# A change to a kernel

A Trainium2 kernel in raw Bass. Each change is traced through the code before it is run; then its result is given, and at the end why.

## The inputs

From the reference program:

~~~python
kernel_name = 'mk_xattn_ffn_d2_seqx_r8_5f6793'
~~~

The reference program's inputs, by name, type and shape:

~~~text
x: float32 [2, 256, 512]
ctx_4096: float32 [2, 512, 512]
mask_BxSxS2_ff0: float32 [2, 256, 512]
L0_xattn_x1_scale: float32 [1]
L0_xattn_x1_zp: float32 [1]
L0_xattn_x2_scale: float32 [1]
L0_xattn_x2_zp: float32 [1]
L0_ffn_w_gate: float32 [1376, 512]
L0_ffn_w_up: float32 [1376, 512]
L0_ffn_w_down: float32 [512, 1376]
L1_xattn_wq: float32 [512, 4096]
L1_xattn_wk: float32 [512, 1024]
L1_xattn_wv: float32 [512, 1024]
L1_xattn_wo: float32 [4096, 512]
L1_ffn_gate_w: float32 [1376, 512]
L1_ffn_up_w: float32 [1376, 512]
L1_ffn_down_w: float32 [512, 1376]
L1_ffn_gate_scale: float32 []
L1_ffn_up_scale: float32 []
L1_ffn_down_scale: float32 []
~~~

## The kernel

This version passes the check below. Parts that the changes do not touch are left out, as marked.

~~~python
from contextlib import ExitStack
import numpy as np
import concourse.bass as bass
from concourse import mybir
ALU = mybir.AluOpType
ACT = mybir.ActivationFunctionType
AX = mybir.AxisListType
F32 = mybir.dt.float32
F32R = mybir.dt.float32r
BF16 = mybir.dt.bfloat16
FP8 = mybir.dt.float8e4
U32 = mybir.dt.uint32
U16 = mybir.dt.uint16
I32 = mybir.dt.int32
P = 128
BATCH, SEQ, D, CTX = 2, 256, 512, 512
TOK = BATCH * SEQ
NT = TOK // P
KD = D // P
CTOK = BATCH * CTX
NCT = CTOK // P
NH, NKV, DH = 32, 8, 128
# ... lines 23 to 26 left out
NMX = 3 * NI
MXT = 4
NFULL = NMX // MXT
NCH = NFULL + 1
CH = MXT * D
# ... lines 32 to 49 stand in the diff
LIFT = 2.0 ** 22
FLOOR = 1.5 * 2.0 ** 20
HALF = 2 * D
NSLOT = 4
# ... lines 54 to 61 left out
        self.sem, self.n = sem, 0
# ... lines 63 to 65 left out
def after(eng, sem, value):
    if isinstance(value, int) and value <= 0:
        return
    eng.wait_ge(sem, value)
# ... lines 70 to 73 left out
def build(nc, x, ctx_rows, ctx_cols, mask, scalars, ident, rope_k, rope_q, mxw, mxw_last,
          wk, wv, wq, wo, gate_w, up_w, down_w, k_scr, v_scr, out):
    with ExitStack() as ctx:
        def sem(name):
            return ctx.enter_context(nc.semaphore(name))
        def sb(name, shape, dt, scope=ctx):
            return scope.enter_context(nc.sbuf_tensor(name, shape, dt))
        ps = ctx.enter_context(nc.psum_tensor("ps", [P, 8 * 512], F32))
        psb = ps[:].bitcast(BF16)
        def bank(n, cols=512):
            return ps[:, n * 512:n * 512 + cols]
        def query_bank(head):
            return bank(7 if isinstance(head, int) and head == 1 else 6)
        def project_bank(V, i):
            return bank(6 if isinstance(V, int) and V == NUNIT - 1 and i == 1 else 7)
        def bank16(n, cols):
            return psb[:, n * 1024:n * 1024 + cols]
        X = sb("X", [P, NT, D], F32)
        ropeK = sb("ropeK", [P, 2, CTX], F32)
# ... lines 93 to 96 left out
        sc = sb("sc", [P, 8], F32)
# ... lines 98 to 103 left out
        with ExitStack() as a:
            ctxT = sb("ctxT", [P, KD, CTOK], F32, a)
            wk_sb = sb("wk_sb", [P, 2, KD, DH], F32, a)
            k_st = sb("k_st", [P, NSLOT, CTX], F32, a)
            wv_sb = sb("wv_sb", [P, KD, NKV * DH], F32, a)
            v_st = sb("v_st", [P, NSLOT, 512], F32, a)
# ... lines 110 to 124 left out
            with ExitStack() as b:
                ctx_f = sb("ctx_f", [P, NCT, D], F32, b)
                q2 = sb("q2", [P, NCT, D], BF16, b)
# ... lines 128 to 133 stand in the diff
                f6 = sb("f6", [P, NT * D], FP8, b)
                f6c = sb("f6c", [P, NT * D], BF16, b)
                int_q = sb("int_q", [P, 2, IPAD], BF16, b)
                int_T = sb("int_T", [P, 2, IPAD], BF16, b)
        with ExitStack() as a:
            wo_sb = sb("wo_sb", [P, 2, 2, 2, D], F32R, a)
            ffn_raw = sb("ffn_raw", [P, 2, 3, D], F32, a)
            mask_sb = sb("mask_sb", [P, NT, CTX], F32, a)
            xt = sb("xt", [P, 2, KD, TOK], F32R, a)
            kr = sb("kr", [P, 2, CTX], F32, a)
            kr_swp = sb("kr_swp", [P, 2, CTX], F32, a)
            vr = sb("vr", [P, 2, 4, DH], F32, a)
            kt = sb("kt", [P, 2, 2, CTX], F32R, a)
# ... lines 147 to 155 left out
            prob = sb("prob", [P, NTILE, CTX], F32, a)
# ... lines 157 to 160 left out
        with ExitStack() as a:
            sb("skip_raw_mask", [P, 8 * D + 6 * D + NT * CTX], F32, a)
            xt_again = sb("xt_again", [P, 2, KD, TOK], F32R, a)
            fw = sb("fw", [P, 2, 3, 2, D], F32R, a)
            silu1 = sb("silu1", [P, 2, 512], F32, a)
# ... lines 166 to 172 stand in the diff
        wk_in = [sem(f"wk_in{i}") for i in range(2)]
        mx_in = [sem(f"mx_in{i}") for i in range(NRAW)]
# ... lines 175 to 179 left out
        q1_ready, q2_ready = sem("q1_ready"), sem("q2_ready")
# ... lines 181 to 188 left out
        mx_ready, mx_turned, mx_kept = sem("mx_ready"), sem("mx_turned"), sem("mx_kept")
        k_sums, k_cosed, k_swapped = sem("k_sums"), sem("k_cosed"), sem("k_swapped")
# ... lines 191 to 196 stand in the diff
        gu_sums, silu_ready, inter_ready = sem("gu_sums"), sem("silu_ready"), sem("inter_ready")
        intq_ready, intq_turned, intT_ready = sem("intq_ready"), sem("intq_turned"), sem("intT_ready")
# ... lines 199 to 218 left out
        g1_sums, u1_sums, silu1_ready, int1_ready = sem("g1_sums"), sem("u1_sums"), sem("silu1_ready"), sem("int1_ready")
        int1h_ready, int1_split = sem("int1h_ready"), sem("int1_split")
# ... lines 221 to 240 stand in the diff
                return keys_out(i, j)
            if kind == "v":
# ... lines 243 to 248 left out
        def _(sp):
            def mx_load(i):
                after(sp, mx_free, 2 * (i - NRAW + 1))
                if i == NFULL:
                    sp.dma_start(mx_raw[:, i % NRAW, 0:D], mxw_last).then_inc(mx_in[i % NRAW], 16)
                else:
                    sp.dma_start(mx_raw[:, i % NRAW], mxw[i]).then_inc(mx_in[i % NRAW], 16)
            def k_load(i):
# ... lines 257 to 263 stand in the diff
                seq = VALUES.index((i, n))
                sp.wait_ge(v_copied, seq + 1)
                sp.dma_start(v_scr[4 * n:4 * n + 4, :, i].rearrange("g p c -> p g c"),
                             v_st[:, seq % NSLOT].rearrange("p (g c) -> p g c", g=4)).then_inc(v_stored[seq % NSLOT], 16)
            def stores(units):
                for kind, i, j in units:
                    if kind == "k":
                        key_store(i, j)
                    else:
                        value_store(i, j)
            def ctxT_load(b):
                sp.dma_start(ctxT[:, :, b * CTX:(b + 1) * CTX], ctx_cols[:, b * CTX:(b + 1) * CTX].rearrange("(k p) c -> p k c", p=P)).then_inc(ctxT_in[b], 16)
# ... lines 276 to 309 stand in the diff
                    after(sp, wq_split, h - 1)
                    sp.dma_start(wq_raw[:, par], wq[bass.ds(h, 1)].rearrange("o p k c -> (o p) k c")).then_inc(wq_in[par], 16)
# ... lines 312 to 315 left out
            def keys_load(g, b):
                if within(g, NKV):
                    after(sp, k_split, 2 * (g - 1) + b + 1)
                    rows = k_scr[bass.ds(g, 1), b].rearrange("o p c -> (o p) c")
                    sp.dma_start(kr[:, b], rows).then_inc(kr_in[b], 16)
                    if not first_keys(g):
                        sp.dma_start(kr_swp[0:64, b], rows[64:128]).then_inc(kr_in[b], 16)
                        sp.dma_start(kr_swp[64:128, b], rows[0:64]).then_inc(kr_in[b], 16)
            def values_load(g, b):
                if within(g, NKV):
                    after(sp, v_split, 2 * (g - 1) + b + 1)
                    sp.dma_start(vr[:, b], v_scr[bass.ds(g, 1), :, 4 * b:4 * b + 4].rearrange("o p t c -> (o p) t c")).then_inc(vr_in[b], 16)
            def unit(U, u, g):
# ... lines 329 to 348 left out
            for i, b in LATE_KEYS[:4]:
                key_store(i, b)
            sp.wait_ge(ffn0_done, NT)
            for U in range(4):
                unit(U, U, 0)
# ... lines 354 to 360 stand in the diff
            for U in range(NUNIT - 4, NUNIT):
                unit(U, U % 4, NKV - 1)
# ... lines 363 to 380 left out
        def _(pe):
            mm = nc.tensor.matmul
            def take(unit):
                n = place[unit]
                if n >= len(ROTATE):
                    pe.wait_ge(*drained(rotation[n - len(ROTATE)]))
                return rotating(unit)
            def turn_quantised(turn):
                for h in range(2):
                    n = take(("q", turn, h))
                    for k in range(2):
                        for t in range(NT):
                            last = nc.tensor.transpose(bank16(n, HALF)[:, k * TOK + t * P:k * TOK + (t + 1) * P],
                                                       q1[:, t, (2 * h + k) * P:(2 * h + k + 1) * P], idb[:])
                    last.then_inc(q1_turned, 1)
            def attention0(b):
                pe.wait_ge(q2_ready, b + 1)
                n = take(("l", b, 0))
                for k in range(KD):
                    last = mm(bank(n), ones[:], q2[:, 4 * b + k], start=(k == 0), stop=(k == KD - 1))
                last.then_inc(l0_sums, 1)
                for t in range(2):
                    n = take(("l", b, t + 1))
                    for k in range(KD):
                        last = mm(bank(n), q1T[:, k, (2 * b + t) * P:(2 * b + t + 1) * P], q2[:, 4 * b + k], start=(k == 0), stop=(k == KD - 1))
                    last.then_inc(l0_sums, 1)
            def mx_turn(i, h):
                pe.wait_ge(mx_ready, i + 1)
                after(pe, mx_kept, 2 * i + h)
                for t in range(1 if i == NFULL else 2):
                    for k in range(KD):
                        lo = t * D + k * P
                        last = nc.tensor.transpose(bank16(0, HALF)[:, lo:lo + P],
                                                   mx_w[:, i % 2, h * HALF + lo:h * HALF + lo + P], idb[:])
                last.then_inc(mx_turned, 1)
            def key_part(i, b, n, parts):
                for k in parts:
                    last = mm(bank(n), wk_sb[:, i % 2, k], ctxT[:, k, b * CTX:(b + 1) * CTX], start=(k == 0), stop=(k == KD - 1))
# ... lines 419 to 425 left out
            def values(i, h, n):
# ... lines 427 to 430 left out
                for k in range(KD):
                    last = mm(bank(n), ctxT[:, k, i * P:(i + 1) * P], wv_sb[:, k, h * 512:(h + 1) * 512], start=(k == 0), stop=(k == KD - 1))
# ... lines 433 to 440 left out
            keys(0, 0, 0)
            for i in range(NFULL):
# ... lines 443 to 449 stand in the diff
                if i > 0:
                    mx_turn(i - 1, 1)
                if i == Q_AT:
                    pe.wait_ge(q1_ready, NT)
                    turn_quantised(0)
                if i == L0_AT - 1:
                    pe.wait_ge(q1T_ready, 2)
# ... lines 457 to 465 stand in the diff
            def gate_up(t):
                for c, (lo, hi) in enumerate(slices):
# ... lines 468 to 470 left out
                    for m in range(2):
                        for k in range(KD):
                            last = mm(bank(4 + 2 * (n % 2) + m, w).rearrange("p (t c) -> p t c", c=P), q1T[:, k, t * P:(t + 1) * P],
# ... lines 474 to 494 left out
            def down(t):
                pe.wait_ge(intT_ready, t + 1)
                if t == 1:
                    pe.wait_ge(*keys_out(*LATE_KEYS[0]))
                after(pe, ffn0_done, t - 1)
                for c in range(NI):
# ... lines 501 to 508 stand in the diff
            late_keys(0, range(2, 4))
            pe.wait_ge(mx_kept, 2 * NFULL + 1)
# ... lines 511 to 522 left out
            def turn_rows(turn, banks):
                for t in range(NT):
# ... lines 525 to 527 left out
                    for k in range(KD):
                        last = nc.tensor.transpose(bank(banks[k])[:, t * P:(t + 1) * P], xhat[:, t, k * P:(k + 1) * P], idf[:])
# ... lines 530 to 536 left out
            def score(U, u, j, g):
# ... lines 538 to 545 left out
                if isinstance(U, int) and n == 1:
                    pe.wait_ge(*keys_out(*LATE_KEYS[3]))
                cols = slice(b * SEQ + (j % 2) * P, b * SEQ + (j % 2) * P + P)
                three(bank(j % 2), [qt[:, pair, hh, s, cols] for s in range(2)], [kt[:, s, b] for s in range(2)],
                      True, True).then_inc(scores, 1)
            def turn_probs(U, u, j):
# ... lines 552 to 557 left out
                if isinstance(V, int) and n < 2:
                    pe.wait_ge(*keys_out(*LATE_KEYS[2 + 2 * n]))
# ... lines 560 to 576 left out
            def query(U, u, j):
# ... lines 578 to 585 left out
                for n in range(4 * j - 4, 4 * j):
                    k, l, r = steps[n]
                    if isinstance(H, int) and H == 0 and n == 0:
                        pe.wait_ge(*keys_out(*LATE_KEYS[1]))
# ... lines 590 to 611 left out
            def unit(U, u, g):
# ... lines 613 to 623 left out
            for U in range(-3, 4):
                unit(U, U % 4, U // 4)
            with pe.Fori(1, NKV - 1) as g:
                for u in range(4):
                    unit(4 * g + u, u, g)
            for U in range(NUNIT - 4, NUNIT + 3):
                unit(U, U % 4, U // 4)
            pe.wait_ge(proj_added, 2 * NUNIT)
            turn_rows(3, ROW_BANKS[1])
            def gate_up1(c, p):
                pe.wait_ge(fw_split, 2 * c + 1)
                after(pe, int1_ready, c - 1)
                for m, done in ((0, g1_sums), (1, u1_sums)):
                    for k in range(KD):
                        if isinstance(c, int) and c == 0 and m == 0:
                            pe.wait_ge(xtl_ready, KD + k + 1)
                        last = three(bank(2 * m + p), [fw[:, p, m, s, k * P:(k + 1) * P] for s in range(2)],
                                     [xt_again[:, s, k] for s in range(2)], k == 0, k == KD - 1)
                    last.then_inc(done, 1)
            def down1(c, p):
                pe.wait_ge(fw_split, 2 * c + 2)
                pe.wait_ge(int1_split, c + 1)
                for t in range(NT):
                    last = three(bank(4 + t), [int1s[:, p, s, t * P:(t + 1) * P] for s in range(2)],
# ... lines 648 to 661 left out
        def _(act):
            copy = nc.scalar.copy
            def keep_quantised(turn):
                for h in range(2):
                    act.wait_ge(q1_turned, 2 * turn + h + 1)
                    copy(q1T[:, 2 * h:2 * h + 2].rearrange("p k c -> p (k c)"), bank16(rotating(("q", turn, h)), HALF)).then_inc(q1T_ready, 1)
# ... lines 668 to 684 stand in the diff
                slot = seq % NSLOT
                after(act, v_stored[slot], 16 * (seq // NSLOT))
                copy(v_st[:, slot], bank(rotating(("v", i, h)))).then_inc(v_copied, 1)
            def mx_keep(i, h):
                n = 1 if i == NFULL else 2
                act.wait_ge(mx_turned, 2 * i + h + 1)
                copy(WT[:, MXT * i + 2 * h:MXT * i + 2 * h + n].rearrange("p t c -> p (t c)"), bank16(0, n * D)).then_inc(mx_kept, 1)
            def mx_lift(i, h):
                n = D if i == NFULL else HALF
# ... lines 694 to 697 left out
            def rows_scale():
                rows = xhat[:].rearrange("p t d -> p (t d)")
                act.wait_ge(ln_ready, NT)
                act.wait_ge(scal_step, 8)
                nc.scalar.activation(rows, rows, ACT.Identity, bias=sc[:, 1:2], scale=sx[:, 0:1]).then_inc(q1_scaled, 1)
                act.wait_ge(q1_scaled, 1)
                nc.scalar.activation(rows, rows, ACT.Identity, bias=sx[:, 6:7]).then_inc(q1_rounded, 1)
            def rows_keep():
                act.wait_ge(q1_clipped, 1)
                for t in range(NT):
# ... lines 708 to 720 stand in the diff
                kind, i, j = unit
                if kind == "k":
                    copy_keys(i, j)
# ... lines 724 to 746 stand in the diff
                copy_unit(STEPS[i][1][0])
# ... lines 748 to 760 stand in the diff
                    n = 3 * t + c
                    act.wait_ge(gu_sums, n + 1)
                    after(act, inter_ready, n - 1)
                    nc.scalar.activation(silu0[:, n % 2, 0:w], bank(4 + 2 * (n % 2), w), ACT.Silu).then_inc(silu_ready, 1)
            def keep_inter(t):
                act.wait_ge(intq_turned, t + 1)
                after(act, down_sums, t - 1)
                copy(int_T[:, t % 2], bank16(0, IPAD)).then_inc(intT_ready, 1)
            silu(0)
            mx_keep(NFULL - 1, 0)
            mx_keep(NFULL - 1, 1)
            silu(1)
            mx_keep(NFULL, 0)
# ... lines 774 to 781 left out
            def rows_high(turn, dst):
                for k in range(KD):
                    act.wait_ge(xh_turned, 4 * turn + k + 1)
                    copy(dst[:, 0, k], bank(ROW_BANKS[turn][k])).then_inc(xth_ready, 1)
            act.wait_ge(kr_in[0], 16)
            copy(kt[:, 0, 0], kr[:, 0]).then_inc(kh_ready, 1)
            act.wait_ge(kr_in[1], 16)
            copy(kt[:, 0, 1], kr[:, 1]).then_inc(kh_ready, 1)
            nc.scalar.activation(rsum[:, 0:1], sc[:, 0:1], ACT.Exp, scale=0.0)
            rows_high(0, xt)
            copy_keys(*LATE_KEYS[3])
            def exponent(U, u, j):
# ... lines 794 to 799 left out
                nc.scalar.activation(prob[:, j], bank(j % 2), ACT.Exp, bias=nmax[:, j:j + 1], scale=-1.0,
                                     accum_out=rsum[:, j:j + 1]).then_inc(exps, 1)
            def probs_high(U, u, j):
# ... lines 803 to 809 left out
                copy(pT[:, v % 2, 0, :, i * P:(i + 1) * P], bank(2 + i % 2).rearrange("p (k c) -> p k c", k=4)).then_inc(ph_ready, 1)
            def unit(U, u, g):
                for j in range(4):
                    if j == 0 and within(U + 2, NH):
# ... lines 814 to 817 left out
                        copy(q_swp[64:128], query_bank(H)[0:64]).then_inc(q_swapped, 1)
                        if isinstance(U, int) and U == 0:
                            copy_keys(*LATE_KEYS[4])
                    if j == 3 and within(U - 2, NUNIT):
# ... lines 822 to 824 left out
                        copy(oT[:, u % 2, 0], bank(4 + u % 2)).then_inc(oh_ready, 1)
                    probs_high(U, u, j)
                    exponent(U, u, j)
                    if j == 2 and within(U + 2, NH):
# ... lines 829 to 831 left out
                        copy(qt[:, par // 2, par % 2, 0], q_cos[:]).then_inc(qh_ready, 1)
                    if j == 1 and u == 3 and not first_keys(g + 1) and within(g + 1, NKV):
                        act.wait_ge(key_roped, 2 * g + 1)
                        after(act, scores, 4 * U)
                        copy(kt[:, 0, 0], kr[:, 0]).then_inc(kh_ready, 1)
                    if j == 1 and u == 0 and not first_keys(g) and within(g, NKV):
                        act.wait_ge(key_roped, 2 * g)
                        after(act, scores, 4 * U)
                        copy(kt[:, 0, 1], kr[:, 1]).then_inc(kh_ready, 1)
                    if j == 3 and u < 2 and within(g, NKV):
                        act.wait_ge(vr_in[u], 16 * (g + 1))
                        after(act, pv_sums, U - 1)
                        copy(vt[:, 0, u], vr[:, u]).then_inc(vh_ready, 1)
            for U in range(-3, 4):
                unit(U, U % 4, U // 4)
            with act.Fori(1, NKV - 1) as g:
                for u in range(4):
                    unit(4 * g + u, u, g)
            for U in range(NUNIT - 4, NUNIT + 3):
                unit(U, U % 4, U // 4)
            def silu_slice(c, p):
                act.wait_ge(g1_sums, c + 1)
                after(act, int1_ready, c - 1)
                nc.scalar.activation(silu1[:, p], bank(p), ACT.Silu, scale=sc[:, 4:5]).then_inc(silu1_ready, 1)
            def inter_high(c, p):
                act.wait_ge(int1_ready, c + 1)
                after(act, u1_sums, c + 1)
                copy(int1s[:, p, 0], int1[:, p]).then_inc(int1h_ready, 1)
# ... lines 860 to 868 left out
        def _(pool):
            tt = nc.gpsimd.tensor_tensor
# ... lines 871 to 873 left out
            def width(i):
                return D if i == NFULL else CH
            def scale_in(i):
                pool.wait_ge(mx_scale, i + 1)
                n, p = width(i), i % NRAW
                tt(blocks(mx_raw[:, p, 0:n]), blocks(mx_raw[:, p, 0:n]), over(mx_r[:, p, 0:n // BLK], n // BLK), ALU.mult).then_inc(mx_scaled, 1)
            def scale_out(i):
                pool.wait_ge(mx_rounded, i + 1)
                after(pool, mx_turned, 2 * (i - 1))
                n, p, e = width(i), i % 2, i % NRAW
                tt(blocks(mx_w[:, p, 0:n]), blocks(mx_q[:, p, 0:n]), over(mx_e[:, e, 0:n // BLK], n // BLK), ALU.mult).then_inc(mx_ready, 1)
# ... lines 885 to 905 stand in the diff
                fp6_out(int_q[:, t % 2], IPAD, t + 1, intq_ready)
            def split(high, low, raw, h_done, l_done, count):
                pool.sem_inc(pool_past_wait, 1)
                nc.gpsimd.tensor_scalar(high, raw, 1.0, 1.0, ALU.mult, ALU.mult).then_inc(h_done, 1)
                pool.wait_ge(h_done, count)
                tt(low, raw, high.bitcast(F32), ALU.subtract).then_inc(l_done, 1)
            def unit(U, u, g):
                for j in range(4):
                    V, v, i = (U, u, j - 1) if j else (U - 1, (u - 1) % 4, 3)
                    if within(V, NUNIT):
                        pool.wait_ge(inverse, 4 * V + i + 1)
                        pool.sem_inc(pool_past_wait, 1)
                        nc.gpsimd.tensor_scalar(prob[:, i], prob[:, i], rinv[:, i:i + 1], 1.0, ALU.mult, ALU.mult).then_inc(probs, 1)
                    if j == 0 and within(U + 2, NH):
                        pool.wait_ge(q_swapped, U + 3)
                        tt(q_swp[:].rearrange("p (b c) -> p b c", b=BATCH), q_swp[:].rearrange("p (b c) -> p b c", b=BATCH),
                           ropeQ[:, 1].unsqueeze(1).to_broadcast([P, BATCH, SEQ]), ALU.mult).then_inc(q_sined, 1)
# ... lines 923 to 928 left out
                    if j == 3 and u in (1, 2) and within(g + 1, NKV) and not first_keys(g + 1):
                        b = u - 1
                        pool.wait_ge(kr_in[b], 48 * g + 64)
                        tt(kr[:, b], kr[:, b], ropeK[:, 0], ALU.mult).then_inc(key_cosed, 1)
                        tt(kr_swp[:, b], kr_swp[:, b], ropeK[:, 1], ALU.mult).then_inc(key_sined, 1)
                    if j == 2 and within(U - 1, NH):
# ... lines 935 to 937 left out
                        if isinstance(H, int) and H == 0:
                            pool.wait_ge(k_sums, 2 * NKV)
# ... lines 940 to 945 left out
            for U in range(-3, 4):
                unit(U, U % 4, U // 4)
            with pool.Fori(1, NKV - 1) as g:
# ... lines 949 to 952 left out
            def split_gate_up(c, p, turn):
# ... lines 954 to 956 left out
                for m in range(2):
                    nc.gpsimd.tensor_scalar(fw[:, p, m, 0], ffn_raw[:, p, m], 1.0, 1.0, ALU.mult, ALU.mult).then_inc(fwh_ready, 1)
                pool.wait_ge(fwh_ready, 3 * c + 2)
                tt(fw[:, p, 0:2, 1], ffn_raw[:, p, 0:2], fw[:, p, 0:2, 0].bitcast(F32), ALU.subtract).then_inc(fw_split, 1)
            def split_down(c, p):
                after(pool, d1_sums, NT * (c - 1))
                pool.sem_inc(pool_past_wait, 1)
                nc.gpsimd.tensor_scalar(fw[:, p, 2, 0], ffn_raw[:, p, 2], 1.0, 1.0, ALU.mult, ALU.mult).then_inc(fwh_ready, 1)
                pool.wait_ge(fwh_ready, 3 * c + 3)
                tt(fw[:, p, 2, 1], ffn_raw[:, p, 2], fw[:, p, 2, 0].bitcast(F32), ALU.subtract).then_inc(fw_split, 1)
# ... lines 967 to 979 left out
        def _(dve):
            tt, ts, stt = nc.vector.tensor_tensor, nc.vector.tensor_scalar, nc.vector.scalar_tensor_tensor
# ... lines 982 to 987 left out
            def row_stats(t):
                ln.mark(nc.vector.bn_stats(stats[:, t], X[:, t]))
# ... lines 990 to 996 left out
            def standardise(lo, hi):
                dve.wait_ge(ln_step, ln.n)
                var, r, step = var_eps[:, lo:hi], rstd[:, lo:hi], newton[:, lo:hi]
                chain(ln, ts(var, meanvar[:, lo:hi, 1], 1e-5, None, ALU.add))
                chain(ln, ts(r.bitcast(I32), var.bitcast(I32), -0.5, float(0x5F3759DF), ALU.mult, ALU.add))
                for _ in range(3):
                    chain(ln, stt(step, r, -0.5, r, ALU.mult, ALU.mult))
                    chain(ln, tt(step, step, var, ALU.mult))
                    chain(ln, stt(r, step, 1.5, r, ALU.add, ALU.mult))
                for t in range(lo, hi):
                    ts(xhat[:, t], X[:, t], meanvar[:, t, 0:1], rstd[:, t:t + 1], ALU.subtract, ALU.mult).then_inc(ln_ready, 1)
            def layernorm():
                for t in range(NT):
                    row_stats(t)
                normalise(0, NT)
# ... lines 1012 to 1019 stand in the diff
                scal.mark(ts(sx[:, 2:3], sc[:, 1:2], -1.0, 128.0, ALU.mult, ALU.add))
                chain(scal, ts(sx[:, 3:4], sc[:, 3:4], -1.0, 128.0, ALU.mult, ALU.add))
                scal.mark(tt(sx[:, 4:5], sc[:, 0:1], sc[:, 2:3], ALU.mult))
# ... lines 1023 to 1028 stand in the diff
            def clip_context(b):
                dve.wait_ge(q2_rounded, b + 1)
                rows_b = rows(ctx_f[:, 4 * b:4 * b + 4])
                ts(rows_b, rows_b, ROUND, ROUND + 255.0, ALU.max, ALU.min).then_inc(q2_clipped, 1)
            def sum_rows():
                dve.wait_ge(q1_ready, NT)
                chain(quant, ts(rs1[:, 1], rs1[:, 0], sx[:, 3:4], None, ALU.mult))
            def attention0(b):
                dve.wait_ge(l0_sums, 3 * b + 1)
                ts(col[:], bank(rotating(("l", b, 0))), sx[:, 5:6], sx[:, 2:3], ALU.add, ALU.mult).then_inc(l0_read, 1)
                dve.wait_ge(l0_read, 3 * b + 1)
                for t in range(2):
                    dve.wait_ge(l0_sums, 3 * b + t + 2)
                    stt(xhat[:, 2 * b + t], bank(rotating(("l", b, t + 1))), rs1[:, 1, 2 * b + t:2 * b + t + 1], col[:], ALU.add, ALU.add).then_inc(l0_read, 1)
                dve.wait_ge(l0_read, 3 * b + 3)
                for t in range(2 * b, 2 * b + 2):
                    stt(X[:, t], xhat[:, t], sx[:, 4:5], X[:, t], ALU.mult, ALU.add).then_inc(l0_done, 1)
            def width(i):
                return D if i == NFULL else CH
            def mx_peaks(i):
                p, n = i % NRAW, width(i)
                dve.wait_ge(mx_in[p], 16 * (i // NRAW + 1))
                nc.vector.tensor_reduce(mx_amax[:, 0:n // BLK], blocks(mx_raw[:, p, 0:n]), AX.X, ALU.max, apply_absolute_value=True).then_inc(mxa_step, 1)
            def mx_exponents(i):
# ... lines 1053 to 1057 left out
                ts(mx_r[:, p, 0:m].bitcast(I32), mx_e[:, p, 0:m].bitcast(I32), -1.0, -(2.0 ** 24), ALU.mult, ALU.add).then_inc(mx_scale, 1)
            def mx_round(i, h):
                p, n = i % 2, D if i == NFULL else HALF
                v = mx_raw[:, i % NRAW, h * HALF:h * HALF + n]
                lo = LIFT_BANK[h] * 1024
                lifted = psb[:, lo:lo + 2 * n].rearrange("p (n h) -> p n h", h=2)[:, :, 1]
                dve.wait_ge(mx_lifted, 2 * i + h + 1)
                stt(v, lifted, FLOOR, v, ALU.max, ALU.add).then_inc(mx_added, 1)
                dve.wait_ge(mx_added, 2 * i + h + 1)
                after(dve, mx_ready, i - 1)
                stt(mx_q[:, p, h * HALF:h * HALF + n], lifted, FLOOR, v, ALU.max, ALU.subtract).then_inc(mx_free, 1)
            def mx_clip(i):
# ... lines 1070 to 1085 stand in the diff
                chain(f6s, ts(f6_amax[:, 0:m], f6_amax[:, 0:m], 2.0 ** -100, None, ALU.max))
                chain(f6s, ts(f6_amax[:, 0:m].bitcast(U32), f6_amax[:, 0:m].bitcast(U32), EXP_MASK, None, ALU.bitwise_and))
                chain(f6s, ts(f6_r[:, 0:m].bitcast(I32), f6_amax[:, 0:m].bitcast(I32), -1.0, float(0x7F000000), ALU.mult, ALU.add))
                chain(f6s, ts(f6_r[:, 0:m], f6_r[:, 0:m], 2.0 ** -4, None, ALU.mult))
                chain(f6s, tt(blocks(f6[:, 0:n]), blocks(src), over(f6_r[:, 0:m], m), ALU.mult, saturate=False))
            def fp6_clip(n, earlier):
                m = n // BLK
                for s, count in earlier:
# ... lines 1094 to 1111 stand in the diff
                    clip_rows()
                if i == 2:
                    sum_rows()
# ... lines 1115 to 1134 stand in the diff
                for c, (lo, hi) in enumerate(bounds):
                    n = 3 * t + c
                    dve.wait_ge(silu_ready, n + 1)
                    tt(int0[:, lo:hi], silu0[:, n % 2, 0:hi - lo], bank(5 + 2 * (n % 2), hi - lo), ALU.mult).then_inc(inter_ready, 1)
            def inter_quantise(t):
                dve.wait_ge(inter_ready, 3 * t + 3)
                fp6(int0[:], IPAD)
                fp6_clip(IPAD, [(q1_ready, NT + 1), (intq_ready, t)])
            def add_down(t):
                dve.wait_ge(down_sums, t + 1)
                tt(X[:, t], bank(2 + t % 2), X[:, t], ALU.add).then_inc(ffn0_done, 1)
# ... lines 1146 to 1162 left out
            def rows_low(turn, dst):
                for k in range(KD):
                    dve.wait_ge(xth_ready, 4 * turn + k + 1)
                    tt(dst[:, 1, k], bank(ROW_BANKS[turn][k]), dst[:, 0, k].bitcast(F32), ALU.subtract).then_inc(xtl_ready, 1)
            rows_low(0, xt)
            for b in range(BATCH):
                dve.wait_ge(kh_ready, b + 1)
                tt(kt[:, 1, b], kr[:, b], kt[:, 0, b].bitcast(F32), ALU.subtract).then_inc(k_split, 1)
            dve.wait_ge(mask_in, 16)
            def unit(U, u, g):
                for j in range(4):
                    if j % 2 == 1 and within(U - 3, NUNIT):
# ... lines 1175 to 1177 left out
                        tt(X[:, tile], project_bank(V, i), X[:, tile], ALU.add).then_inc(proj_added, 1)
# ... lines 1179 to 1182 left out
                    if j == 3 and within(U - 2, NUNIT):
                        dve.wait_ge(oh_ready, U - 1)
                        tt(oT[:, u % 2, 1], bank(4 + u % 2), oT[:, u % 2, 0].bitcast(F32), ALU.subtract).then_inc(o_split, 1)
# ... lines 1186 to 1201 left out
                    if j == 0 and within(U + 2, NH):
# ... lines 1203 to 1207 left out
                        tt(q_cos[:].rearrange("p (b c) -> p b c", b=BATCH), query_bank(H).rearrange("p (b c) -> p b c", b=BATCH),
                           ropeQ[:, 0].unsqueeze(1).to_broadcast([P, BATCH, SEQ]), ALU.mult).then_inc(q_cosed, 1)
# ... lines 1210 to 1214 left out
                    if j == 1 and within(U + 2, NH):
                        dve.wait_ge(q_sined, U + 3)
                        dve.wait_ge(q_cosed, U + 3)
                        tt(q_cos[:], q_cos[:], q_swp[:], ALU.add).then_inc(q_roped, 1)
                    if j == 2 and within(U + 2, NH):
                        par = (u + 2) % 4
                        dve.wait_ge(qh_ready, U + 3)
                        tt(qt[:, par // 2, par % 2, 1], q_cos[:], qt[:, par // 2, par % 2, 0].bitcast(F32), ALU.subtract).then_inc(q_split, 1)
                    if j == 2 and u in (3, 0) and not first_keys(g + 1 if u == 3 else g) and within(g + 1 if u == 3 else g, NKV):
                        b = 0 if u == 3 else 1
                        dve.wait_ge(kh_ready, 2 * (g + 1) + 1 if u == 3 else 2 * g + 2)
                        tt(kt[:, 1, b], kr[:, b], kt[:, 0, b].bitcast(F32), ALU.subtract).then_inc(k_split, 1)
                    if (u, j) in ((2, 2), (3, 0)) and within(g + 1, NKV) and not first_keys(g + 1):
# ... lines 1228 to 1230 left out
                        tt(kr[:, b], kr[:, b], kr_swp[:, b], ALU.add).then_inc(key_roped, 1)
                    if j == 0 and u in (1, 2) and within(g, NKV):
                        b = u - 1
                        dve.wait_ge(vh_ready, 2 * g + b + 1)
                        tt(vt[:, 1, b], vr[:, b], vt[:, 0, b].bitcast(F32), ALU.subtract).then_inc(v_split, 1)
# ... lines 1236 to 1242 left out
            def inter1(c, p):
                dve.wait_ge(silu1_ready, c + 1)
                dve.wait_ge(u1_sums, c + 1)
                stt(int1[:, p], bank(2 + p), sc[:, 5:6], silu1[:, p], ALU.mult, ALU.mult).then_inc(int1_ready, 1)
                dve.wait_ge(int1h_ready, c + 1)
                tt(int1s[:, p, 1], int1[:, p], int1s[:, p, 0].bitcast(F32), ALU.subtract).then_inc(int1_split, 1)
# ... lines 1249 to 1257 left out
            for t in range(NT):
                dve.wait_ge(d1_sums, NT * (NI - 1) + t + 1)
                stt(res[:, t], bank(4 + t), sc[:, 6:7], X[:, t], ALU.mult, ALU.add).then_inc(res_ready, 1)
# ... lines 1261 to 1266 left out
def kernel(x, ctx_4096, mask_BxSxS2_ff0, L0_xattn_x1_scale, L0_xattn_x1_zp, L0_xattn_x2_scale, L0_xattn_x2_zp,
# ... lines 1268 to 1308 left out
    k_scr = nc.dram_tensor("k_scr", (NKV, BATCH, P, CTX), F32, kind="Internal").ap()
# ... lines 1310 to 1314 left out
~~~

## The check

Each version is built for the chip and then run in the instruction-level simulator with its race detector on. The run must end, and the outputs must be finite and agree with the reference within bounds. A version can fail by a data race, a semaphore race, a deadlock, NaN or inf, wrong values, a read of memory that it has not written, or a refusal by the build. The simulator fills memory that was never written with NaN and refuses most reads of bytes that still belong to an earlier tile.

## Change 1, to the kernel above

~~~diff
--- before.py
+++ after.py
@@ -32,18 +32,18 @@
 ROW_BANKS = ([4, 5, 0, 7], [4, 5, 6, 7])
 STEPS = (
     ([("v", 0, 0), ("v", 1, 0), ("v", 2, 0), ("v", 3, 0)], [("k", 0, 1)]),
-    ([("v", 0, 1), ("v", 1, 1)], [("k", 1, 0)]),
-    ([("k", 1, 1), ("v", 2, 1)], [("k", 2, 0)]),
-    ([("v", 3, 1), ("k", 2, 1)], [("v", 4, 0)]),
-    ([("v", 4, 1), ("k", 3, 0)], [("k", 3, 1)]),
-    ([("v", 5, 0), ("v", 5, 1)], [("k", 4, 0)]),
-    ([("k", 4, 1), ("v", 6, 0)], [("v", 6, 1)]),
-    ([("v", 7, 0), ("v", 7, 1)], [("k", 5, 0)]),
+    ([("v", 0, 1), ("v", 1, 1), ("k", 1, 0)], [("k", 1, 1)]),
+    ([("v", 2, 1), ("k", 2, 0)], [("v", 3, 1)]),
+    ([("k", 2, 1), ("v", 4, 0)], [("v", 4, 1)]),
+    ([("k", 3, 0), ("k", 3, 1)], [("v", 5, 0)]),
+    ([("v", 5, 1), ("k", 4, 0)], [("k", 4, 1)]),
+    ([("v", 6, 0), ("v", 6, 1)], [("v", 7, 0)]),
+    ([("v", 7, 1)], [("k", 5, 0)]),
 )
 LATE_KEYS = ((5, 1), (6, 0), (6, 1), (7, 0), (7, 1))
 LATE_BANK = (3, 6, 2, 1, 3)
 VALUES = [unit[1:] for step in STEPS for part in step for unit in part if unit[0] == "v"]
-KEYS_AT = {1: 2, 3: 3, 4: 4, 5: 5}
+KEYS_AT = {1: 2, 2: 3, 4: 4, 5: 5}
 Q_AT, L0_AT = 1, 4
 EXP_MASK = 0x7F800000
 ROUND = 1.5 * 2.0 ** 23
@@ -128,6 +128,7 @@
             with ExitStack() as b:
                 sb("skip_ctx_f", [P, NCT, D], F32, b)
                 k_swp = sb("k_swp", [P, 2, CTX], F32, b)
+                k_own = sb("k_own", [P, 2, CTX], F32, b)
             with ExitStack() as b:
                 silu0 = sb("silu0", [P, 2, 512], F32, b)
                 int0 = sb("int0", [P, IPAD], F32, b)
@@ -166,7 +167,8 @@
             int1 = sb("int1", [P, 2, 512], F32, a)
             int1s = sb("int1s", [P, 2, 2, 512], F32R, a)
             res = sb("res", [P, NT, D], F32, a)
-        x_in, id_in, sc_in, ctx_in = sem("x_in"), sem("id_in"), sem("sc_in"), sem("ctx_in")
+        x_in, id_in, sc_in = sem("x_in"), sem("id_in"), sem("sc_in")
+        ctx_in = [sem(f"ctx_in{i}") for i in range(2)]
         ctxT_in = [sem(f"ctxT_in{i}") for i in range(2)]
         wv_in = [sem(f"wv_in{i}") for i in range(2)]
         rk_in = sem("rk_in")
@@ -191,6 +193,7 @@
         k_sined, k_roped, k_copied = sem("k_sined"), sem("k_roped"), sem("k_copied")
         key_cosed, key_sined, key_roped = sem("key_cosed"), sem("key_sined"), sem("key_roped")
         k_stored = [sem(f"k_stored{i}") for i in range(NSLOT)]
+        k0_stored = sem("k0_stored")
         v_sums, v_copied = sem("v_sums"), sem("v_copied")
         v_stored = [sem(f"v_stored{i}") for i in range(NSLOT)]
         f6_step, f6_clipped = sem("f6_step"), sem("f6_clipped")
@@ -221,20 +224,21 @@
         d1_sums, res_ready, stored = sem("d1_sums"), sem("res_ready"), sem("stored")
         rotation = []
         for i in range(NFULL):
-            rotation += STEPS[i][0] + STEPS[i][1]
+            rotation += STEPS[i][0]
+            if i == NFULL - 1:
+                rotation += [("q", 1, 0), ("q", 1, 1)]
+            rotation += STEPS[i][1]
             if i == Q_AT:
                 rotation += [("q", 0, 0), ("q", 0, 1)]
             if i == L0_AT - 1:
                 rotation += [("l", 0, 0), ("l", 0, 1), ("l", 0, 2)]
             if i == L0_AT:
                 rotation += [("l", 1, 0), ("l", 1, 1), ("l", 1, 2)]
-        rotation += [("q", 1, 0), ("q", 1, 1)]
         place = {unit: n for n, unit in enumerate(rotation)}
         def rotating(unit):
             return ROTATE[place[unit] % len(ROTATE)]
         def keys_out(i, b):
-            n = 2 * i + b
-            return (k_roped, n + 1) if i == 0 else (k_copied, n - 1)
+            return k_copied, 2 * i + b + 1
         def drained(unit):
             kind, i, j = unit
             if kind == "k":
@@ -257,7 +261,7 @@
                 after(sp, k_sums, 2 * (i - 1))
                 sp.dma_start(wk_sb[:, i % 2], wk[i]).then_inc(wk_in[i % 2], 16)
             def key_store(i, b):
-                slot = (2 * i + b) % NSLOT
+                slot = (2 * i + b - 2) % NSLOT
                 sp.wait_ge(*keys_out(i, b))
                 sp.dma_start(k_scr[i, b], k_st[:, slot]).then_inc(k_stored[slot], 16)
             def value_store(i, n):
@@ -276,34 +280,41 @@
             def wv_load(n):
                 sp.dma_start(wv_sb[:, :, n * 512:(n + 1) * 512],
                              wv[:, n * 512:(n + 1) * 512].rearrange("(k p) c -> p k c", p=P)).then_inc(wv_in[n], 16)
+            def ctx_load(b):
+                rows = slice(b * CTX, (b + 1) * CTX)
+                sp.dma_start(ctx_f[:, 4 * b:4 * b + 4], ctx_rows[rows, :].rearrange("(t p) d -> p t d", p=P)).then_inc(ctx_in[b], 16)
+            sp.dma_start(sc[:], scalars).then_inc(sc_in, 16)
             k_load(0)
             ctxT_load(0)
+            sp.dma_start(X[:], x.rearrange("(t p) d -> p t d", p=P)).then_inc(x_in, 16)
+            wv_load(0)
             mx_load(0)
-            sp.dma_start(X[:], x.rearrange("(t p) d -> p t d", p=P)).then_inc(x_in, 16)
-            sp.dma_start(sc[:], scalars).then_inc(sc_in, 16)
-            wv_load(0)
+            mx_load(1)
             sp.dma_start(idf[:], ident).then_inc(id_in, 16)
-            mx_load(1)
+            ctxT_load(1)
+            wv_load(1)
+            mx_load(2)
             sp.dma_start(ropeK[:], rope_k).then_inc(rk_in, 16)
-            ctxT_load(1)
-            mx_load(2)
-            wv_load(1)
             k_load(1)
-            key_store(0, 0)
+            ctx_load(0)
             stores(STEPS[0][0])
-            sp.dma_start(ctx_f[:], ctx_rows.rearrange("(t p) d -> p t d", p=P)).then_inc(ctx_in, 16)
             mx_load(NRAW)
-            stores(STEPS[0][1])
+            ctx_load(1)
             for i in range(1, NFULL):
                 if i in KEYS_AT:
                     k_load(KEYS_AT[i])
                 if i + NRAW <= NFULL:
                     mx_load(i + NRAW)
+                if i == 1:
+                    for b in range(2):
+                        sp.wait_ge(k_roped, b + 1)
+                        sp.dma_start(k_scr[0, b], k_own[:, b]).then_inc(k0_stored, 16)
                 stores(STEPS[i][0] + STEPS[i][1])
             k_load(6)
             sp.wait_ge(mx_turned, 2 * NFULL + 1)
+            sp.wait_ge(k0_stored, 32)
             for slot in range(NSLOT):
-                sp.wait_ge(k_stored[slot], 16 * ((11 - slot + NSLOT - 1) // NSLOT))
+                sp.wait_ge(k_stored[slot], 16 * ((9 - slot + NSLOT - 1) // NSLOT))
                 sp.wait_ge(v_stored[slot], 16 * 2 * NCT // NSLOT)
             def wq_load(h, par):
                 if within(h, NH):
@@ -354,7 +365,7 @@
                 if U == 0:
                     key_store(*LATE_KEYS[4])
             for slot in range(NSLOT):
-                sp.wait_ge(k_stored[slot], 16 * 2 * NKV // NSLOT)
+                sp.wait_ge(k_stored[slot], 16 * ((2 * NKV - 2 - slot + NSLOT - 1) // NSLOT))
             with sp.Fori(1, NKV - 1) as g:
                 for u in range(4):
                     unit(4 * g + u, u, g)
@@ -443,7 +454,10 @@
                 project_context(STEPS[i][0])
                 if i == 1:
                     pe.wait_ge(consts_ready, 2)
-                    pe.wait_ge(k_roped, 1)
+                    pe.wait_ge(*keys_out(0, 0))
+                if i == NFULL - 1:
+                    pe.wait_ge(q1_ready, NT + 1)
+                    turn_quantised(1)
                 if i > 0:
                     mx_turn(i - 1, 0)
                 project_context(STEPS[i][1])
@@ -457,9 +471,8 @@
                     attention0(0)
                 if i == L0_AT:
                     attention0(1)
-            pe.wait_ge(q1_ready, NT + 1)
-            turn_quantised(1)
             pe.wait_ge(q1T_ready, 4)
+            pe.wait_ge(*keys_out(5, 0))
             pe.wait_ge(mx_free, 2 * NFULL)
             pe.wait_ge(mx_kept, 12)
             slices = [(0, 4), (4, 8), (8, 11)]
@@ -501,8 +514,8 @@
                     last = mm(bank(2 + t % 2), int_T[:, t % 2, c * P:(c + 1) * P], WT[:, 2 * NI + c], start=(c == 0), stop=(c == NI - 1))
                 last.then_inc(down_sums, 1)
             gate_up(0)
+            mx_turn(NFULL - 1, 0)
             late_keys(0, range(0, 2))
-            mx_turn(NFULL - 1, 0)
             mx_turn(NFULL - 1, 1)
             gate_up(1)
             mx_turn(NFULL, 0)
@@ -668,17 +681,21 @@
             def key_bank(i, b):
                 if (i, b) in LATE_KEYS:
                     return LATE_BANK[LATE_KEYS.index((i, b))]
+                if (i, b) == (0, 0):
+                    return 0
                 return rotating(("k", i, b))
             def copy_keys(i, b):
                 act.wait_ge(k_sums, 2 * i + b + 1)
-                slot = (2 * i + b) % NSLOT
-                after(act, k_stored[slot], 16 * (i // 2))
+                seq = 2 * i + b - 2
+                slot = seq % NSLOT
+                after(act, k_stored[slot], 16 * (seq // NSLOT))
                 copy(k_st[:, slot], bank(key_bank(i, b))).then_inc(k_copied, 1)
             def swap(b):
                 act.wait_ge(k_sums, b + 1)
-                n = 0 if b == 0 else rotating(("k", 0, b))
+                n = key_bank(0, b)
                 copy(k_swp[0:64, b], ps[64:128, n * 512:(n + 1) * 512])
                 copy(k_swp[64:128, b], ps[0:64, n * 512:(n + 1) * 512]).then_inc(k_swapped, 1)
+                copy(k_own[:, b], bank(n)).then_inc(k_copied, 1)
             def copy_values(i, h):
                 seq = VALUES.index((i, h))
                 act.wait_ge(v_sums, seq + 1)
@@ -708,13 +725,14 @@
                     nc.scalar.activation(q1[:, t], xhat[:, t], ACT.Identity, bias=sx[:, 7:8], accum_out=rs1[:, 0, t:t + 1]).then_inc(q1_ready, 1)
             def context_scale(b):
                 rows = ctx_f[:, 4 * b:4 * b + 4].rearrange("p t d -> p (t d)")
-                if b == 0:
-                    act.wait_ge(ctx_in, 16)
+                act.wait_ge(ctx_in[b], 16)
                 nc.scalar.activation(rows, rows, ACT.Identity, bias=sc[:, 3:4], scale=sx[:, 1:2]).then_inc(q2_scaled, 1)
                 act.wait_ge(q2_scaled, b + 1)
                 nc.scalar.activation(rows, rows, ACT.Identity, bias=sx[:, 6:7]).then_inc(q2_rounded, 1)
             def context_keep(b):
                 act.wait_ge(q2_clipped, b + 1)
+                if b == 0:
+                    act.wait_ge(k0_stored, 32)
                 nc.scalar.activation(q2[:, 4 * b:4 * b + 4].rearrange("p t d -> p (t d)"), ctx_f[:, 4 * b:4 * b + 4].rearrange("p t d -> p (t d)"),
                                      ACT.Identity, bias=sx[:, 7:8]).then_inc(q2_ready, 1)
             def copy_unit(unit):
@@ -724,23 +742,29 @@
                 else:
                     copy_values(i, j)
             swap(0)
+            copy_values(0, 0)
+            copy_values(1, 0)
             mx_lift(0, 0)
             mx_lift(0, 1)
+            rows_scale()
+            copy_values(2, 0)
             act.wait_ge(id_in, 16)
             copy(idb[:], idf[:]).then_inc(consts_ready, 1)
-            copy_values(0, 0)
-            rows_scale()
-            copy_values(1, 0)
-            copy_values(2, 0)
             mx_lift(1, 0)
             copy_values(3, 0)
             mx_lift(1, 1)
+            swap(1)
             rows_keep()
-            swap(1)
             for i in range(1, NFULL):
                 copy_unit(STEPS[i][0][0])
                 mx_lift(i + 1, 0)
-                copy_unit(STEPS[i][0][1])
+                if i == 1:
+                    copy_unit(STEPS[i][0][1])
+                    context_scale(0)
+                for unit in STEPS[i][0][2 if i == 1 else 1:]:
+                    copy_unit(unit)
+                if i == NFULL - 1:
+                    keep_quantised(1)
                 if i + 1 < NFULL:
                     mx_lift(i + 1, 1)
                 mx_keep(i - 1, 0)
@@ -748,13 +772,11 @@
                 mx_keep(i - 1, 1)
                 if i == Q_AT:
                     keep_quantised(0)
-                    context_scale(0)
                 if i == 2:
                     context_keep(0)
                     context_scale(1)
                 if i == 3:
                     context_keep(1)
-            keep_quantised(1)
             widths = [512, 512, 384]
             def silu(t):
                 for c, w in enumerate(widths):
@@ -885,21 +907,27 @@
             def fp6_out(dst, n, turn, done):
                 pool.wait_ge(f6_clipped, turn + 1)
                 tt(blocks(dst), blocks(f6c[:, 0:n]), over(f6_e[:, 0:n // BLK], n // BLK), ALU.mult).then_inc(done, 1)
-            def key_sine(b):
+            def key_rotate(b):
+                if b == 0:
+                    pool.wait_ge(rk_in, 16)
                 pool.wait_ge(k_swapped, b + 1)
+                pool.wait_ge(*keys_out(0, b))
                 tt(k_swp[:, b], k_swp[:, b], ropeK[:, 1], ALU.mult).then_inc(k_sined, 1)
+                tt(k_own[:, b], k_own[:, b], ropeK[:, 0], ALU.mult).then_inc(k_cosed, 1)
+                pool.wait_ge(k_sined, b + 1)
+                pool.wait_ge(k_cosed, b + 1)
+                tt(k_own[:, b], k_own[:, b], k_swp[:, b], ALU.add).then_inc(k_roped, 1)
             scale_in(0)
-            pool.wait_ge(rk_in, 16)
-            key_sine(0)
             scale_in(1)
             for i in range(NFULL):
-                if i == 1:
-                    key_sine(1)
                 if i + 2 <= NFULL:
                     scale_in(i + 2)
-                scale_out(i)
                 if i == L0_AT + 2:
                     fp6_out(q1[:].rearrange("p t d -> p (t d)"), NT * D, 0, q1_ready)
+                scale_out(i)
+                if i == 0:
+                    key_rotate(0)
+                    key_rotate(1)
             scale_out(NFULL)
             for t in range(NT):
                 after(pool, intq_turned, t - 1)
@@ -1012,8 +1040,6 @@
             def rows(ap):
                 return ap.rearrange("p t d -> p (t d)")
             def quantise_rows():
-                dve.wait_ge(x_in, 16)
-                layernorm()
                 dve.wait_ge(sc_in, 16)
                 scal.mark(nc.vector.reciprocal(sx[:, 0:1], sc[:, 0:1]))
                 scal.mark(nc.vector.reciprocal(sx[:, 1:2], sc[:, 2:3]))
@@ -1023,6 +1049,8 @@
                 scal.mark(ts(sx[:, 5:6], sx[:, 3:4], float(D), None, ALU.mult))
                 scal.mark(nc.vector.memset(sx[:, 6:7], ROUND))
                 chain(scal, nc.vector.memset(sx[:, 7:8], -(ROUND + 128.0)))
+                dve.wait_ge(x_in, 16)
+                layernorm()
             def clip_rows():
                 dve.wait_ge(q1_rounded, 1)
                 ts(rows(xhat[:]), rows(xhat[:]), ROUND, ROUND + 255.0, ALU.max, ALU.min).then_inc(q1_clipped, 1)
@@ -1070,16 +1098,6 @@
                 p, n = i % 2, width(i)
                 dve.wait_ge(mx_free, 2 * i + (1 if i == NFULL else 2))
                 ts(mx_q[:, p, 0:n], mx_q[:, p, 0:n], 1.5, -1.5, ALU.min, ALU.max).then_inc(mx_rounded, 1)
-            def key_cosine(b):
-                n = 0 if b == 0 else rotating(("k", 0, b))
-                dve.wait_ge(rk_in, 16)
-                dve.wait_ge(k_swapped, b + 1)
-                tt(bank(n), bank(n), ropeK[:, 0], ALU.mult).then_inc(k_cosed, 1)
-            def key_rotate(b):
-                n = 0 if b == 0 else rotating(("k", 0, b))
-                dve.wait_ge(k_cosed, b + 1)
-                dve.wait_ge(k_sined, b + 1)
-                tt(k_st[:, b], bank(n), k_swp[:, b], ALU.add).then_inc(k_roped, 1)
             def fp6(src, n):
                 m = n // BLK
                 chain(f6s, nc.vector.tensor_reduce(f6_amax[:, 0:m], blocks(src), AX.X, ALU.max, apply_absolute_value=True))
@@ -1094,18 +1112,16 @@
                     after(dve, s, count)
                 ts(f6_e[:, 0:m], f6_amax[:, 0:m], 2.0 ** 4, None, ALU.mult)
                 ts(f6c[:, 0:n], f6[:, 0:n], 7.5 / 64, -7.5 / 64, ALU.min, ALU.max).then_inc(f6_clipped, 1)
+            quantise_rows()
             mx_peaks(0)
             mx_exponents(0)
-            quantise_rows()
             mx_peaks(1)
             mx_exponents(1)
             for i in range(NFULL):
                 mx_round(i, 0)
-                if i < 2:
-                    key_cosine(i)
                 mx_round(i, 1)
-                if i < 2:
-                    key_rotate(i)
+                if i in (L0_AT, L0_AT + 1):
+                    attention0(i - L0_AT)
                 if i + 2 <= NFULL:
                     mx_peaks(i + 2)
                 if i == 0:
@@ -1115,20 +1131,18 @@
                     clip_context(0)
                 if i == 3:
                     clip_context(1)
-                if i == L0_AT:
-                    attention0(0)
                 if i == L0_AT + 1:
-                    attention0(1)
                     dve.wait_ge(l0_done, NT)
                     layernorm()
                 if i == L0_AT + 2:
                     dve.wait_ge(ln_ready, 2 * NT)
                     fp6(rows(xhat[:]), NT * D)
                     fp6_clip(NT * D, [])
+                if i == NFULL - 1:
+                    mx_round(NFULL, 0)
                 mx_clip(i)
                 if i + 2 <= NFULL:
                     mx_exponents(i + 2)
-            mx_round(NFULL, 0)
             mx_clip(NFULL)
             bounds = [(0, 512), (512, 1024), (1024, IPAD)]
             def inter_products(t):
~~~

### Trace

1. Hunks in order.
- STEPS and KEYS_AT: unit order and wk load steps.
- k_own: [P, 2, CTX] F32, placed after k_swp.
- ctx_in becomes two semaphores, and k0_stored is new.
- rotation: ("q",1,·) now sits between the two parts of step 7. keys_out becomes k_copied, 2i+b+1.
- SP: key slot is (2i+b-2)%4, loads are reordered, k_own is stored at i=1, and final counts change.
- PE: bank 0 wait, turn_quantised(1) moved, a keys_out(5,0) wait added, mx_turn(7,0) before the late key part.
- ACT: swap also copies to k_own, k_st slots shift, copies, context_scale and keep_quantised are reordered.
- Pool: key_rotate replaces key_sine, and fp6_out precedes scale_out(6).
- DVE: key work removed, quantise_rows first, attention0 and mx_round(8,0) earlier.

2. Is k_copied consistent with its new count? ACT increments it in swap(0), swap(1), then per copied key. The key order in STEPS is 01 | 10, 11 | 20 | 21 | 30, 31 | 40, 41 | none | 50. (0,0) gives 1, (0,1) gives 2, (1,0) gives 3, (5,0) gives 11, and (5,1) gives 12. This equals 2i+b+1 every time. Only ACT increments it.

3. k_st slots. seq for (1,0) is 0, (5,0) is 8, (7,1) is 13. Before the late keys there are 9 stores. `(9 - slot + NSLOT - 1) // NSLOT` gives 3, 2, 2, 2, matching seqs 0,4,8 / 1,5 / 2,6 / 3,7. For all 14 stores the later formula gives 4, 4, 3, 3, which is right. The copy of (7,1) uses slot 1 and needs k_stored[1] at 48, meaning seqs 1, 5, 9. Seq 9 is (5,1), stored in the `LATE_KEYS[:4]` loop. No slot is reused early.

4. Value slots. VALUES becomes 00,10,20,30,01,11,21,31,40,41,50,51,60,61,70,71, which is 16 distinct units. ACT copies v40 (seq 8, slot 0) at i=3 and needs v_stored[0] at 32, so seq 4 must be stored. SP does that at i=1, after mx_load(4) (mx_free 4) and k_roped 2. Seq 15 needs seq 11, v51, stored at SP i=5 after mx_free 12. Both can be met before the copies that need them.

5. Rotation. ROTATE is not printed; its length matters through take() and rotating(). PE order matches the list: with three banks, v71 is 32, q10 33, q11 34, k50 35. take(k50) waits on the drain of v71. Before gate_up, PE waits `q1T_ready, 4` and `keys_out(5, 0)`, so the last q units and k50 are all drained. That replaces the protection that q being last used to give, and late keys or down may then use banks 2 and 3. ACT's order is v71, lift(8,0), keep_quantised(1), mx_keep(6,0), k50. This agrees with PE's order.

6. Bank 0. PE writes key (0,0) there, and ACT reads it three times, the last read incrementing k_copied. mx_turn(0,0) first overwrites it after `pe.wait_ge(*keys_out(0, 0))`. ScalarE's queue is strict FIFO, and the final read carries the increment. The DVE no longer touches bank 0 for keys. For (0,1) the next taker waits on k_copied 2, likewise after all three reads.

7. k_own bytes. ctx_f takes 8*512*4 = 16384 bytes and q2 takes 8192. k_swp is 16384 to 20480 from the base, k_own 20480 to 24576. These are q2[:, 0:4] and q2[:, 4:8]. Could context_keep overwrite them too soon? context_keep(0) has `act.wait_ge(k0_stored, 32)`, reached only after both stores, which follow k_roped 2, which follows Pool's reads of k_swp. context_keep(1) follows on ACT. ctx_f itself does not overlap either, so the two ctx_loads are free to run. Space does not grow, since int_T already ends at 27136.

8. Pool key_rotate. Its operands are k_swp, k_own and ropeK, all SBUF, so the ban on PSUM for GpSimd is respected. It waits rk_in 16, k_swapped b+1 and k_copied b+1. The add waits k_sined and k_cosed b+1, covering the Q7 caution that consecutive Pool instructions are no barrier. SP waits `k_roped, b + 1` before each DMA. k0_stored is shared by two DMAs, but every wait on it asks for the full 32. SP waits that total before leaving this phase, so k_scr[0] is written before keys_load(0).

9. Deadlock early? Pool i=0 runs scale_in(2), scale_out(0), then rotates both halves. scale_in(2) needs exponents(2), after DVE's clip_rows, which needs ACT's rows_scale. On ACT that sits after two value copies and lifts (0,·), for which scale_in(0) suffices. The order inside DVE i=0 is partly unprinted. swap(1) needs lift(1,1): scale_in(1) precedes the Pool loop, and mx_free 2 comes from round(0,1). None of them waits for key_rotate. SP's i=1 needs mx_free 4 from round(1,1), whose lift ACT has issued before swap(1). No cycle.

10. wk loads. k_load(2) at i=1 waits k_sums 2. k_load(3) at i=2 waits 4, met by (1,1) in step 1. k_load(4) at i=4 waits 6, met by (2,1) in step 3. k_load(5) at i=5 waits 8, met by step 4. Keys (3,0) at step 4 and (4,0) at step 5 find their loads issued.

11. Middle trip, attention0. At DVE i=4 it waits l0_sums 3. PE's i=3 takes need k21, v40 and v41 drained, all copied by ACT i=3. ACT there needs lift(4,1), with mx_free 8 from round(3,1), and mx_turn(2,0), with mx_ready 3 from scale_out(2) after clip(2). PE at i=4 then takes places 20 to 22, waiting on l0_read 1 to 3, and ACT's lifts (5,0),(5,1) need rounds (4,0),(4,1), issued before attention0(0). At i=5 attention0(1) waits l0_sums 6, for which ACT needs v50; q2_ready 2 follows clip_context(1) at i=3. It moves forward.

12. Late trip. Pool i=6 runs scale_in(8), which needs exponents(8) at the end of DVE i=6. DVE's fp6_clip there has an empty list. fp6_out then writes q1, whose earlier PE reads ended before mx_turned 8, seen in scale_out(5). q1_ready reaches 5 and PE i=7 proceeds; scale_out(6) needs mx_turned 10 from PE i=5. mx_round(8,0) in DVE i=7 needs lifted 17 from ACT i=7, and mx_ready 7 from scale_out(6), which frees mx_q[0]. Then mx_clip(7) needs mx_free 16, already met.

13. gate_up writes banks 4 to 7 after mx_free 16, while round(8,0) is increment 17. LIFT_BANK and gate_up's first lines are left out. The change only moves that read earlier on the DVE and alters no count, so it is not judged further.

14. mx_turn(7,0) before the late key part needs mx_ready 8 and mx_kept 14. The latter is mx_keep(6,1), before silu(0) on ACT. The former needs mx_turned 12 from PE i=6.

15. DVE prologue. The eight scal increments now precede layernorm, and ACT waits both ln_ready NT and scal_step 8 in rows_scale. ctx_in[b] is waited per half before context_scale(b). Neither leaves a read without its writer.

16. Weighing. No fault was followed to an end. The riskiest new access is context_keep overwriting k_swp and k_own, closed by `act.wait_ge(k0_stored, 32)`. The residual risk lies in left-out lines, chiefly the late key waits and the gate_up guard. The forecast is a pass.

Verdict before the run: it passes the check (chance of passing: 85 in 100).

### Result

The version passed the check. It also gave the right result on a Trainium2 chip.

## Why change 1 passed

A near version failed with a data race:

~~~text
PsumBankConflict: PSUM bank conflict (core 0): Activation READ(ps) and the earlier PE WRITE(ps) both use PSUM bank 7, partitions 0-31, and nothing orders them: the earlier instruction is PE instruction #291 and engine Activation is only synchronized with PE instructions through #268.
Prior Instruction I-765 :  PE Matmult out=[dt.float32@ps_set+3584:[[4096, 128], [1, 512]]] in=[dt.bfloat16@WT_set+7936:[[16896, 128], [512, 4], [1, 128]], dt.bfloat16@q1T_set+1024:[[2048, 128], [1, 128]]] start_tensor_calc=False stop_tensor_calc=False tile_size=(128, 128) tile_position=(0, 0) 
[cut]
~~~

From that version to this one:

~~~diff
--- before.py
+++ after.py
@@ -473,4 +473,5 @@
                     attention0(1)
             pe.wait_ge(q1T_ready, 4)
+            pe.wait_ge(*keys_out(5, 0))
             pe.wait_ge(mx_free, 2 * NFULL)
             pe.wait_ge(mx_kept, 12)
~~~

The weakest place is the entry to `gate_up(0)`. The change moves `("q", 1, 0)` and `("q", 1, 1)` ahead of `("k", 5, 0)` in `rotation`. On ACT `keep_quantised(1)` now runs before `copy_unit` of that key.

Before the change the key copy came first on ACT, whose queue is strict FIFO, so `pe.wait_ge(q1T_ready, 4)` also covered it. That cover is gone. `mx_free` at 16 and `mx_kept` at 12 do not supply it either, since `mx_keep(5, 1)` gives the twelfth. `pe.wait_ge(*keys_out(5, 0))` restores it: it waits `k_copied` 11, the increment of that very copy.

The near version lacks only this line. In its message the PE write at `ps_set+3584` is bank 7 (7*512). Weights `WT_set+7936` are tile 15, k = 2, and `q1T_set+1024` is k = 2, t = 0, so this is the second slice of `gate_up(0)` with m = 1, into `bank(4 + 2 * (n % 2) + m, w)`. The Activation read is likely `copy_keys(5, 0)`, as its text is cut and `ROTATE` is not printed.

The deciding rule comes from the message: two engines on one bank with nothing ordering them. The Trainium skill's page "PSUM — Partial Sum Buffer" likewise asks for ordering by bank and quadrant.

The trace in hindsight. The forecast was right. Step 5 decided it: it saw that q no longer came last in `rotation` and that `keys_out(5, 0)` replaces that protection. It named banks 2 and 3 as the next use, while the near run shows bank 7 under `gate_up`.

Step 5's "With three banks" is a guess, since `ROTATE` is left out, and step 11's drains rest on it. Steps 9 and 13 rest partly on left-out lines.

Step 16 ranked the `context_keep` overwrite as riskiest; its wait does hold, but the near run shows the gate_up entry was the live edge. The pass settles the open doubts on deadlock, late keys and `LIFT_BANK` for the checker, and the chip run gave the right result.

To carry over. When units that share rotating PSUM banks change order, check which copy is now last on the reading engine, and that the next phase's writer waits on that copy's own increment, or on one that now follows it on that engine, rather than on one that used to follow it.
